# A change to a kernel

A Trainium2 kernel in raw Bass. Each change is traced through the code before it is run; then its result is given, and at the end why.

## The inputs

The reference program's inputs, by name, type and shape:

~~~text
L0_attn_x: float16 [4, 512, 512]
L0_attn_Wq: float16 [512, 512]
L0_attn_Wk: float16 [512, 128]
L0_attn_Wv: float16 [512, 128]
L0_attn_Wo: float16 [512, 512]
L0_ffn_SU_ug: float32 [512]
L0_ffn_SU_dp: float32 [2048]
L0_ffn_Wscale_ug: float32 [4096]
L0_ffn_Wscale_dp: float32 [512]
L0_ffn_W_up: float32 [2048, 512]
L0_ffn_W_gate: float32 [2048, 512]
L0_ffn_W_down: float32 [512, 2048]
L1_attn_Wq: float32 [384, 512]
L1_attn_Wk: float32 [384, 512]
L1_attn_Wv: float32 [384, 512]
L1_attn_Wo: float32 [512, 384]
L1_attn_Wb: float32 [6, 512]
L1_attn_Wa: float32 [6, 512]
L1_attn_Wg: float32 [384, 512]
L1_attn_conv_q: float32 [384, 4]
L1_attn_conv_k: float32 [384, 4]
L1_attn_conv_v: float32 [384, 4]
L1_attn_o_norm_w: float32 [64]
L1_attn_A_log: float32 [6]
L1_attn_dt_bias: float32 [6]
L1_ffn_up_weight: float32 [2048, 512]
L1_ffn_down_weight: float32 [512, 2048]
L1_ffn_up_scale: float32 [2048]
L1_ffn_down_scale: float32 [512]
L1_ffn_output_scale: float32 [1]
~~~

## The kernel

This version passes the check below. Parts that the changes do not touch are left out, as marked.

~~~python
import concourse.bass as bass
from concourse import mybir
from contextlib import ExitStack
F32 = mybir.dt.float32
F16 = mybir.dt.float16
I32 = mybir.dt.int32
ALU = mybir.AluOpType
ACT = mybir.ActivationFunctionType
AX = mybir.AxisListType
P = 128
B, T, D = 4, 512, 512
KT = D // P
TT = T // P
# ... lines 14 to 23 left out
ONE = 1
RAISE = 16.0
def layer0(nc, d, x1_dram):
    ctx = ExitStack()
    with ctx:
# ... lines 29 to 87 left out
        S = {n: sem(n) for n in (
            "turns", "x_in0", "x_in1", "x_in2", "x_in3", "const_in", "w_in0", "w_in1", "dn_in", "proj_in", "scal_in",
            "stats", "mvr", "sd_ready", "rs_ready", "xn_ready", "xnT_ps", "xnT_ready",
            "amax_ready", "amax_all", "pow_a", "pow_b", "suc_ready", "bf1", "bf2", "ug_ps", "ug_hi_ready", "ug_lo_ready",
            "sc_ready", "dbf", "dn_ps", "dn_ready", "init",
            "q_ps", "k_ps", "q_ready", "k_ready", "sa_ps", "max_done", "mT_ps", "qka_ready",
# ... lines 94 to 96 left out
        def settle(eng):
            eng.sem_inc(S["turns"], 1)
# ... lines 99 to 104 left out
        def start(eng, who):
            for n in OWN0[who]:
                eng.sem_inc(S[n], ONE)
        block = ctx.enter_context(nc.Block())
        @block.sync
        def _(sp):
# ... lines 111 to 136 left out
            with sp.Fori(0, B) as b:
                for tt in range(TT):
                    sp.wait_ge(S["x1_ready"], (b * TT + tt - 1 if tt >= 2 else b * TT) + ONE)
                    settle(sp)
# ... lines 141 to 144 left out
                    settle(sp)
                    sp.dma_start(x1_dram[b, tt - 1], x1[:, (tt - 1) % 2, :]).then_inc(S[f"x1_out{(tt - 1) % 2}"], 16)
                sp.wait_ge(S["x1_ready"], b * TT + TT + ONE)
                settle(sp)
# ... lines 149 to 162 left out
        def _(v):
# ... lines 164 to 187 left out
            v.tensor_reduce(amax[:, 0:1], su_raw[:, :], AX.X, ALU.max,
# ... lines 189 to 200 left out
            for c in range(NCH):
# ... lines 202 to 204 left out
                v.tensor_reduce(amax[:, 1 + c:2 + c], w, AX.XY, ALU.max,
# ... lines 206 to 210 left out
                v.tensor_tensor(tp[:, :, 0, :], wp[:, :, 0, :], wp[:, :, 1, :], ALU.add).then_inc(S["bf1"], 1)
# ... lines 212 to 216 left out
                v.tensor_tensor(bout[:, 0:2, :], bfly[:, 0:2, :], bfly[:, 2:4, :], ALU.add).then_inc(S["bf2"], 1)
# ... lines 218 to 236 left out
            src, dst = dn, h
            for lv in range(3):
                a = src[:, :, :].rearrange("p (a s c) n -> p a s (c n)", s=2, c=1 << lv)
                o = dst[:, :, :].rearrange("p (a s c) n -> p a s (c n)", s=2, c=1 << lv)
                if lv:
                    v.wait_ge(S["dbf"], 2 * lv)
                v.tensor_tensor(o[:, :, 0, :], a[:, :, 0, :], a[:, :, 1, :], ALU.add).then_inc(S["dbf"], 1)
                v.tensor_tensor(o[:, :, 1, :], a[:, :, 0, :], a[:, :, 1, :], ALU.subtract).then_inc(S["dbf"], 1)
                src, dst = dst, src
            v.wait_ge(S["dbf"], 6)
            for i in range(0, FT // 2, 2):
                lo, hi = slice(i, i + 2), slice(i + FT // 2, i + FT // 2 + 2)
                v.tensor_tensor(dn[:, lo, :], h[:, lo, :], h[:, hi, :], ALU.add).then_inc(S["dbf"], 1)
                v.tensor_tensor(dn[:, hi, :], h[:, lo, :], h[:, hi, :], ALU.subtract).then_inc(S["dbf"], 1)
            v.sem_inc(S["max_done"], 2)
            def row_max(un, i):
                v.wait_ge(S["sa_ps"], un * SC + i + 1 + ONE)
                qt, j = divmod(i, G)
                v.tensor_reduce(mS[:, qt, 32 * j + DH:32 * j + DH + 1], SA[i % 2][:, :], AX.X,
# ... lines 256 to 264 left out
            def gate_mul(u, t):
                v.wait_ge(S["tanh_ready"], u * 2 + t + 1)
                v.wait_ge(S["h_ready"], u * 2 + t + ONE)
                v.scalar_tensor_tensor(gs[:, :], tg[:, :], 1.0, GB[2 - t][:, :],
                                       ALU.add, ALU.mult).then_inc(S["gs_done"], 1)
# ... lines 270 to 275 left out
            def normalise(u, g):
# ... lines 277 to 282 left out
                v.tensor_tensor(otok[:, :, bass.ds(g * (G * DH), G * DH)].rearrange("p t (j c) -> p t j c", j=G),
                                ob[:, :, :, 0:DH],
                                rl[:, :].rearrange("p (t j c) -> p t j c", t=TT, c=1).to_broadcast([P, TT, G, DH]),
# ... lines 286 to 289 left out
            with v.Fori(0, B) as b:
# ... lines 291 to 317 left out
                for tt in range(TT):
# ... lines 319 to 323 left out
                    v.scalar_tensor_tensor(th[:, tt % 2, :], th[:, tt % 2, :], 1.0, fd[:, tt % 2, :],
                                           ALU.add, ALU.mult).then_inc(S["g2_done"], 1)
# ... lines 326 to 332 left out
                    v.tensor_tensor(x1[:, tt % 2, :], fd[:, tt % 2, :], xres[:, tt % 2, :], ALU.add).then_inc(S["x1_ready"], 1)
        @block.scalar
        def _(a):
# ... lines 336 to 359 left out
            a.sem_inc(S["p_ready"], 2)
# ... lines 361 to 408 left out
        def _(pe):
# ... lines 410 to 439 left out
            pe.sem_inc(S["pv_done"], 4)
# ... lines 441 to 513 left out
            with pe.Fori(0, B) as b:
# ... lines 515 to 530 left out
                settle(pe)
# ... lines 532 to 612 left out
LH = 6
KW = LH * HD
MT = KW // P
NM = 3 * MT
HH = 3
NW1 = 4 * KW + 2 * LH
CONV = 4
BS = 16
NB = P // BS
LEVELS = (4, 5, 6)
# ... lines 623 to 630 stand in the diff
    v = [("bat",), ("ss",)]
    a = [("ba",)] + [("pre", m) for m in range(NM - 2)] + [("vec",)]
    for tt in range(TT):
        a += [("DT", tt, 0), ("DT", tt, 1)]
        a += [("pre", NM - 2 + tt)] if tt < 2 else [("sT",)] if tt == 2 else []
        v += [("KK", tt, 0), ("KK", tt, 1), ("KQ", tt, 0), ("KQ", tt, 1)]
    for tt in range(TT + 1):
        inv, rec = tt < TT, tt > 0
        v += inv * [("X", tt, 4, 0), ("X", tt, 4, 1)]
        v += rec * [("k", tt - 1), ("v", tt - 1), ("S", tt - 1, 0), ("S", tt - 1, 1)]
        v += inv * [("Y", tt, 4, 0), ("Y", tt, 4, 1)]
        v += rec * [("gate", tt - 1)]
        a += (tt > 1) * [("yT", tt - 2)]
# ... lines 644 to 652 stand in the diff
    assert len(a) % 3 == 0
    return {k: n for n, k in enumerate(v)}, {k: n + KT for n, k in enumerate(a)}
def layer1(nc, d, x1_dram, lt_dram, s_dram, t_dram, out_dram):
    VI, AI = bank_order()
    NV, NA = len(VI), len(AI)
    ctx = ExitStack()
    with ctx:
# ... lines 660 to 668 left out
        ident, upto, after, ones = (cmat[:, i, :] for i in range(4))
        corner = sb("corner", [P, len(LEVELS), P])
        blocks = sb("blocks", [P, P])
# ... lines 672 to 678 left out
        wo1 = sb("wo1", [P, MT, D])
# ... lines 680 to 704 left out
        yT = sb("yT", [P, MT, T])
# ... lines 706 to 710 left out
        gcs = sb("gcs", [P, TT, MT])
        sT = sb("sT", [TT * LH, P])
        ssol = sb("ssol", [2 * SYS, 2, BS])
        big = sb("big", [P, 14, LH, P])
# ... lines 715 to 717 left out
        Tm, TTm = [big[:, 12], GT], [big[:, 13], gU]
        tok = sb("tok", [P, 7, KW])
        Rv, Kt, V2, U, o1, t1, gt = (tok[:, i, :] for i in range(7))
        S_ = sb("S_", [P, 2, MT, HD])
        ssS = sb("ssS", [P, MT, HD])
# ... lines 723 to 726 left out
        Tc = [t[:, :].rearrange("p (t h c) -> p t h c", t=TT, h=LH) for t in
              (ca[:, 0:TT * LH * BS], pre[:, 0, CONV - 1:CONV - 1 + TT * LH * BS])]
# ... lines 729 to 736 left out
        l_in, l_s, t_t, prod, t_n = (tokf[0:2 * SYS, i * 2 * BS * BS:(i + 1) * 2 * BS * BS].rearrange(
            "p (s a c) -> p s a c", s=2, a=BS) for i in range(5))
# ... lines 739 to 741 left out
        OWN = {
            "pe": ["v_full", "a_full", "f_full", "down_full", "sq_used"],
            "act": ["a_took", "tanh_c", "tb_r", "ez_r", "lz_r", "gate_t", "osq", "th_r", "r32_r"],
            "dve": ["v_took", "st_r", "mv_r", "rs0_r", "xs_r", "xh_r", "xl_r", "conv", "sil_r", "beta_r", "az_r",
                    "spl_r", "g_r", "small_r", "gcs_r", "kS_r", "V2_r", "ssS_r", "oss_r", "or_r", "y_r", "fd_r", "g2_r",
                    "out_r", "S0_r", "ls_r", "sub", "inv_r"],
            "pool": ["rs_r", "sq_r", "rn_r", "gU_r", "GTm_r", "eye_r", "T0_r", "orn_r", "gw_r", "hid_r"],
            "sp": ["xb_in", "res_in0", "res_in1", "out0", "out1", "s_out", "s_in", "lt_out", "lt_in0", "lt_in1", "t_out", "t_in0", "t_in1"],
        }
        S = {n: sem("l1_" + n) for n in sum(OWN.values(), []) + [
            "const", "w_in0", "w_in1", "wo_in", "up_in", "dn_in", "turns", "m_h", "m_r", "m_a", "m_p", "un_r", "w1h_r", "w1l_r", "up_r", "down_r",
            "pads", "usn_r", "dsc_r", "negA_r", "onw_r"]}
        def settle(eng):
            eng.sem_inc(S["turns"], 1)
        def start(eng, who):
            for n in OWN[who]:
                eng.sem_inc(S[n], ONE + (3 if n in ("v_took", "a_took") else 0))
        def hb(col, n):
            return col.rearrange("p (h c) -> p h c", c=1).to_broadcast([P, col.shape[-1], n])
        def over(mat, n):
            return mat.rearrange("p (h c) -> p h c", h=1).to_broadcast([P, n, P])
# ... lines 763 to 766 left out
        def _(sp):
# ... lines 768 to 773 left out
            for t, n in ((ident16, "ident16"), (cmat, "cmat"), (corner, "corner"), (blocks, "blocks"), (hsel, "hsel"),
# ... lines 775 to 780 left out
            sp.wait_ge(S["up_r"], 1)
            sp.dma_start(dnst, d["downw"]).then_inc(S["dn_in"], 16)
            with sp.Fori(0, B) as b:
                def load_residual(tt):
                    sp.wait_ge(S[f"out{tt % 2}"], (b * 2 + tt // 2) * 16 + ONE)
                    settle(sp)
# ... lines 787 to 789 left out
                def store_matrices(tt):
                    sp.wait_ge(S["v_took"], b * NV + VI["KK", tt, 1] + 1 + 3 + ONE)
                    sp.dma_start(lt_dram[tt, :, 0:P, :].rearrange("h p i -> p h i"), LT[tt]).then_inc(S["lt_out"], 16)
                def load_blocks(pair):
                    sp.wait_ge(S["lt_out"], (b * TT + 2 * pair + 2) * 16 + ONE)
                    for par in range(2):
                        tt = 2 * pair + par
                        sp.dma_start(l_in[par * SYS:(par + 1) * SYS, pair],
                                     bass.AP(lt_dram.tensor, tt * LH * (P + 1) * P,
                                             [[BS * P + BS, SYS], [P, BS], [1, BS]])).then_inc(S[f"lt_in{pair}"], 16)
# ... lines 800 to 805 left out
                for par in range(2):
                    sp.dma_start(ssol[par * SYS:(par + 1) * SYS],
                                 s_dram.rearrange("(s q h) (b i) -> q (h b) s i", s=2, q=2, i=BS)[par]).then_inc(S["s_in"], 16)
# ... lines 809 to 811 left out
                for pair in range(2):
                    sp.wait_ge(S["inv_r"], b * 2 + pair + 1 + ONE)
                    for i, t in enumerate((t_n, t_t)):
                        sp.dma_start(t_dram[i, 2 * pair:2 * pair + 2].rearrange("q s a c -> (q s) a c"), t[:, pair]).then_inc(S["t_out"], 16)
                    sp.wait_ge(S["t_out"], (b * 2 + pair + 1) * 32 + ONE)
                    for i in range(2):
                        sp.dma_start(Tc[i][:, 2 * pair:2 * pair + 2],
                                     bass.AP(t_dram.tensor, (i * TT + 2 * pair) * SYS * BS * BS,
                                             [[BS, P], [NB * BS * BS, 2 * LH], [1, BS]])).then_inc(S[f"t_in{pair}"], 16)
                sp.wait_ge(S["v_took"], b * NV + VI["SU", TT - 1] + 1 + 3 + ONE)
                settle(sp)
                load_x(b + 1)
                for tt in range(TT):
                    sp.wait_ge(S["out_r"], b * TT + tt + 1 + ONE)
                    settle(sp)
# ... lines 827 to 832 left out
        def _(pool):
# ... lines 834 to 846 left out
            def hidden(b, ht):
                n = b * HT + ht
                pool.wait_ge(S["r32_r"], n + 1 + ONE)
                settle(pool)
                pool.tensor_scalar(hid[:, 0, ht, :], r32s[ht % 2][:, :], 1.0, 1.0, ALU.mult, ALU.mult).then_inc(S["hid_r"], 1)
                pool.wait_ge(S["hid_r"], 2 * n + 1 + ONE)
                pool.tensor_tensor(hid[:, 1, ht, :], r32s[ht % 2][:, :], hid[:, 0, ht, :], ALU.subtract).then_inc(S["hid_r"], 1)
            with pool.Fori(0, B) as b:
                for m in range(2 * MT):
                    n = b * 2 * MT + m
                    pool.wait_ge(S["sil_r"], b * NM + m + 1 + ONE)
                    pool.wait_ge(S["sq_used"], n + ONE)
                    pool.tensor_tensor(sqf[:, :], sil[:, ORDER[m], :], sil[:, ORDER[m], :], ALU.mult).then_inc(S["sq_r"], 1)
                def k_norms():
                    pool.wait_ge(S["v_took"], b * NV + VI["ss",] + 1 + 3 + ONE)
                    pool.tensor_tensor(rn, ssq[:, :, LH:], expo[:, 0:TT * LH].rearrange("p (t h) -> p t h", t=TT),
# ... lines 863 to 868 stand in the diff
                    pool.tensor_tensor(gU, over(upto, LH), hb(gg[:, tt, :], P), ALU.mult).then_inc(S["gU_r"], 1)
                    if tt == 1:
                        k_norms()
                    for hf in range(2):
# ... lines 873 to 901 stand in the diff
                    if tt:
                        pool.wait_ge(S["v_took"], b * NV + VI["gate", tt - 1] + 1 + 3 + ONE)
                        pool.tensor_tensor(gt, gt, onw[:, :], ALU.mult).then_inc(S["gw_r"], 1)
                        pool.wait_ge(S["oss_r"], (w - 1) * 2 + 2 + ONE)
                        pool.tensor_tensor(os_[:, 2, :], os_[:, 1, :], expo[:, 0:LH], ALU.pow).then_inc(S["orn_r"], 1)
                rsqrt_var(b + 1)
        @block.vector
        def _(v):
            start(v, "dve")
            def layernorm(n):
# ... lines 912 to 915 left out
                settle(v)
# ... lines 917 to 919 left out
                v.tensor_scalar(rs0[:, :], mv[:, :, 1], 1e-5, XRAISE ** -2, ALU.add, ALU.mult).then_inc(S["rs0_r"], 1)
# ... lines 921 to 931 left out
            for i in range(2):
                v.wait_ge(S[f"w_in{i}"], 16)
                v.tensor_reduce(am[:, 2 * i:2 * i + 1], wst[:, 2 * i:2 * i + 2], AX.XY, ALU.max,
# ... lines 935 to 938 left out
            v.tensor_reduce(am[:, 1:2], usn[:, :], AX.X, ALU.max, apply_absolute_value=True).then_inc(S["m_r"], 1)
# ... lines 940 to 963 left out
            with v.Fori(0, B) as b:
                def take(*key):
                    v.wait_ge(S["v_full"], b * NV + VI[key] + 1 + ONE)
                    return vbank[VI[key] % 3]
                def mats(bk):
                    return bk[:, 0:HH * P].rearrange("p (h c) -> p h c", h=HH)
                def tile_heads(col, tt):
                    return col[:, tt, :]
                def conv(m):
# ... lines 973 to 977 left out
                    for i in range(1, CONV):
                        v.wait_ge(S["conv"], n * CONV + i + ONE)
                        v.scalar_tensor_tensor(c[:, :], src[:, i:i + T], cw[:, cm, i:i + 1], c[:, :], ALU.mult,
                                               ALU.add).then_inc(S["conv"], 1)
                def silu(m):
                    n = b * NM + m
                    v.wait_ge(S["tanh_c"], n + 1 + ONE)
                    v.scalar_tensor_tensor(sil[:, ORDER[m], :], ct[:, :], 1.0, cas[m % 2][:, :], ALU.add, ALU.mult).then_inc(S["sil_r"], 1)
# ... lines 986 to 990 left out
                v.tensor_tensor(z[:, :, :], bk[:, 0:TT * 2 * LH].rearrange("p (t c) -> p t c", t=TT),
                                ab[:, :].rearrange("p (t c) -> p t c", t=1).to_broadcast([P, TT, 2 * LH]),
                                ALU.add).then_inc(S["v_took"], 1)
                v.wait_ge(S["v_took"], b * NV + VI["bat",] + 1 + 3 + ONE)
# ... lines 995 to 1000 left out
                v.tensor_scalar(beta, tb, 0.5, 0.5, ALU.mult, ALU.add).then_inc(S["beta_r"], 1)
                v.wait_ge(S["lz_r"], b + 1 + ONE)
                v.scalar_tensor_tensor(spl, z[:, :, LH:], 0.0, lz, ALU.max, ALU.add).then_inc(S["spl_r"], 1)
                v.wait_ge(S["spl_r"], b + 1 + ONE)
                v.tensor_tensor(gg, spl, negA[:, :].rearrange("p (t c) -> p t c", t=1).to_broadcast([P, TT, LH]),
# ... lines 1006 to 1009 left out
                bk = take("ss")[:, 0:TT * 2 * LH].rearrange("p (t c) -> p t c", t=TT)
                v.tensor_scalar(ssq[:, :, LH:], bk[:, :, LH:], 4e-6, None, ALU.add)
                v.tensor_scalar(ssq[:, :, 0:LH], bk[:, :, 0:LH], 4e-6, float(HD), ALU.add, ALU.mult).then_inc(S["v_took"], 1)
                def matrices(tt):
                    for nm, dst in (("KK", LT[tt]), ("KQ", BT[tt])):
                        for hf in range(2):
# ... lines 1016 to 1021 stand in the diff
                matrices(1)
                v.wait_ge(S["beta_r"], b + 1 + ONE)
                v.wait_ge(S["rn_r"], b + 1 + ONE)
                v.tensor_tensor(br, beta, rn, ALU.mult).then_inc(S["small_r"], 1)
                small(1)
                v.scalar_tensor_tensor(sn, br, -1.0, rn, ALU.mult, ALU.mult).then_inc(S["small_r"], 1)
                v.tensor_scalar(rvs, br, 0.5, None, ALU.mult).then_inc(S["small_r"], 1)
                v.tensor_scalar(e5, ssq[:, :, 0:LH], 1e-5 * HD, None, ALU.mult).then_inc(S["small_r"], 1)
                conv(8)
# ... lines 1031 to 1036 stand in the diff
                v.tensor_tensor(nbg, sn, vec[:, :, 0:LH], ALU.mult).then_inc(S["small_r"], 1)
                for p in range(2):
# ... lines 1039 to 1062 stand in the diff
                    rt = tt - 1
                    w = b * TT + rt
                    def corner_of(lv):
                        for hf in range(2):
                            bk = take("X", tt, lv, hf)
                            for j in range(HH):
                                hh = hf + 2 * j
                                i = v.scalar_tensor_tensor(E[:, hh, :], bk[:, j * P:(j + 1) * P], sn[:, tt, hh:hh + 1],
                                                           corner[:, lv - LEVELS[0], :], ALU.mult, ALU.mult)
                            i.then_inc(S["v_took"], 1)
                    def add_to(dst, src, *key):
                        for hf in range(2):
                            v.tensor_tensor(dst[:, hf:LH:2, :], mats(take(*key, hf)), src[:, hf:LH:2, :],
                                            ALU.add).then_inc(S["v_took"], 1)
                    if inv:
                        corner_of(4)
                    if tt == 1:
                        v.wait_ge(S["t_out"], (b + 1) * 64 + ONE)
                    if rec:
                        v.tensor_tensor(heads(Kt), heads(take("k", rt)[:, 0:KW]), hb(vec[:, rt, LH:2 * LH], HD), ALU.mult).then_inc(S["v_took"], 1)
                        v.tensor_tensor(heads(Rv), heads(take("v", rt)[:, 0:KW]), hb(rvs[:, rt, :], HD), ALU.mult).then_inc(S["v_took"], 1)
                        def every(t, hf):
                            return heads(t)[:, hf:LH:2, :]
                        for hf in range(2):
                            bk = take("S", rt, hf)[:, 0:KW].rearrange("p (i h c) -> p i h c", i=2, h=HH)
                            v.tensor_tensor(every(t1, hf), bk[:, 0], hb(nbg[:, rt, hf:LH:2], HD), ALU.mult).then_inc(S["kS_r"], 1)
                            v.tensor_tensor(every(o1, hf), bk[:, 1], hb(vec[:, rt, hf:LH:2], HD), ALU.mult).then_inc(S["v_took"], 1)
                        v.wait_ge(S["kS_r"], (w + 1) * 2 + ONE)
                        v.tensor_tensor(V2, t1, Rv, ALU.add).then_inc(S["V2_r"], 1)
                    if inv:
                        add_to(T_, T_, "Y", tt, 4)
                    if rec:
                        cur, nxt = rt % 2, (rt + 1) % 2
                        v.wait_ge(S["gcs_r"], (b + 1) * 2 + ONE)
                        v.tensor_tensor(ssS[:, :, :], S_[:, cur, :, :], gcs[:, rt, :].rearrange("p (h c) -> p h c", c=1).to_broadcast([P, MT, HD]),
                                        ALU.mult).then_inc(S["ssS_r"], 1)
                        v.wait_ge(S["gate_t"], w + 1 + ONE)
                        v.scalar_tensor_tensor(gt, gt, 1.0, take("gate", rt)[:, 0:KW], ALU.add, ALU.mult).then_inc(S["v_took"], 1)
                    if inv:
                        corner_of(5)
# ... lines 1103 to 1114 stand in the diff
                        v.tensor_tensor(os_[:, 1, :], os_[:, 0, :], e5[:, rt, :], ALU.add).then_inc(S["oss_r"], 1)
                    if inv:
                        add_to(RT, TT_, "Z", tt)
                    if rec:
                        v.wait_ge(S["orn_r"], w + 1 + ONE)
                        v.tensor_tensor(heads(o1), heads(o1), hb(os_[:, 2, :], HD), ALU.mult).then_inc(S["or_r"], 1)
                        v.wait_ge(S["or_r"], w + 1 + ONE)
# ... lines 1122 to 1124 left out
                for tt in range(TT):
# ... lines 1126 to 1130 left out
                    v.scalar_tensor_tensor(th[:, :], th[:, :], 1.0, fd[:, :], ALU.add, ALU.mult).then_inc(S["g2_r"], 1)
                    v.wait_ge(S["g2_r"], w + 1 + ONE)
                    v.scalar_tensor_tensor(fd[:, :], take("wo", tt)[:, :], 0.5, th[:, :], ALU.mult, ALU.mult).then_inc(S["v_took"], 1)
                    v.wait_ge(S["v_took"], b * NV + VI["wo", tt] + 1 + 3 + ONE)
                    v.wait_ge(S[f"res_in{tt % 2}"], (b * 2 + tt // 2 + 1) * 16 + ONE)
                    v.tensor_tensor(res[:, tt % 2, :], fd[:, :], res[:, tt % 2, :], ALU.add).then_inc(S["out_r"], 1)
                for i in range(NV - VI["wo", TT - 1] - 1):
                    v.tensor_copy(spare[:, :], take("spare", i)[0:2, 0:1]).then_inc(S["v_took"], 1)
        @block.scalar
        def _(a):
            start(a, "act")
            def turn_x(n, kts):
                for kt in kts:
                    a.wait_ge(S["a_full"], n * NA + kt + 1 + ONE)
                    a.activation(xT[:, kt, :, :].rearrange("p a b -> p (a b)"), abank[kt % 3][:, :].bitcast(F16), ACT.Copy).then_inc(S["a_took"], 1)
            turn_x(0, range(KT))
# ... lines 1147 to 1152 left out
            a.activation(up[:, :, :], upst, ACT.Sign).then_inc(S["up_r"], 1)
            a.wait_ge(S["dn_in"], 16)
            a.activation(down[:, :, :], dnst, ACT.Sign).then_inc(S["down_r"], 1)
# ... lines 1156 to 1158 left out
            with a.Fori(0, B) as b:
# ... lines 1160 to 1162 left out
                def hidden(ht):
                    n = b * HT + ht
                    a.wait_ge(S["f_full"], n + 1 + ONE)
                    a.wait_ge(S["hid_r"], (n - 1) * 2 + ONE if ht >= 2 else b * HT * 2 + ONE)
                    if ht < 2:
                        a.wait_ge(S["sil_r"], (b + 1) * NM + ONE)
                    a.activation(r32s[ht % 2][:, :], fbank[ht % 2][:, :], ACT.Relu, scale=usn[:, ht:ht + 1]).then_inc(S["r32_r"], 1)
# ... lines 1170 to 1181 left out
                def three_mats(dst, fn, *key):
                    a.activation(dst[:, key[-1]:LH:2, :], take(*key)[:, 0:HH * P].rearrange("p (h c) -> p h c", h=HH), fn).then_inc(S["a_took"], 1)
                def decays(tt):
                    for hf in range(2):
                        if tt:
                            a.wait_ge(S["v_took"], b * NV + VI["KQ", tt - 1, hf] + 1 + 3 + ONE)
                        three_mats(GT, ACT.Exp, "DT", tt, hf)
                for m in range(5):
                    tanh_conv(m)
                    evict_pre(m + 2)
                    if m == 1:
                        a.wait_ge(S["v_took"], b * NV + VI["bat",] + 1 + 3 + ONE)
# ... lines 1194 to 1200 left out
                decays(0)
                tanh_conv(6)
                evict_pre(7)
                decays(1)
                tanh_conv(7)
                evict_pre(8)
# ... lines 1207 to 1216 stand in the diff
                    a.activation(yT[:, :, rt * P:(rt + 1) * P], take("yT", rt)[:, 0:KW].rearrange("p (m c) -> p m c", m=MT), ACT.Copy).then_inc(S["a_took"], 1)
                for tt in range(TT + 1):
                    inv, rec = tt < TT, tt > 0
                    rt = tt - 1
                    w = b * TT + rt
                    ups = UP_STEP[tt]
                    if tt > 1:
                        evict_y(tt - 2)
                    if rec:
# ... lines 1226 to 1228 left out
                        a.wait_ge(S["v_full"], b * NV + VI["gate", rt] + 1 + ONE)
                        a.activation(gt, vbank[VI["gate", rt] % 3][:, 0:KW], ACT.Tanh, scale=unh[:, :]).then_inc(S["gate_t"], 1)
                    if ups:
                        hidden(ht)
                        ht += 1
                    if inv:
                        three_mats(TTm[tt % 2], ACT.Copy, "TT", tt, 4, 0)
                        three_mats(TTm[tt % 2], ACT.Copy, "TT", tt, 4, 1)
                    if rec:
                        a.activation(U, take("U", rt)[:, 0:KW], ACT.Copy).then_inc(S["a_took"], 1)
                    if ups > 1:
                        hidden(ht)
                        ht += 1
                    if inv:
                        three_mats(TTm[tt % 2], ACT.Copy, "TT", tt, 5, 0)
                        three_mats(TTm[tt % 2], ACT.Copy, "TT", tt, 5, 1)
                    if rec:
                        a.wait_ge(S["v_took"], b * NV + VI["O", rt] + 1 + 3 + ONE)
                        a.activation(t1, o1, ACT.Square).then_inc(S["osq"], 1)
                evict_y(TT - 1)
                for tt in range(TT):
                    w = b * TT + tt
# ... lines 1251 to 1257 stand in the diff
            pe.wait_ge(S["const"], 16 * 12)
            def turn_x(n, kts):
                for kt in kts:
                    pe.wait_ge(S["a_took"], n * NA + kt + 1 + ONE)
                    pe.wait_ge(S["xl_r"], (n + 1) * TT + ONE)
                    bk = abank[kt % 3][:, :].bitcast(F16)
                    for i, t in enumerate((xh, xl)):
                        for tt in range(TT):
                            mm = pe.transpose(bk[:, i * T + tt * P:i * T + (tt + 1) * P], t[:, tt, kt * P:(kt + 1) * P], ident16[:, :])
                    mm.then_inc(S["a_full"], 1)
            turn_x(0, range(KT))
            pe.wait_ge(S["wo_in"], 16)
            pe.wait_ge(S["w1l_r"], KT)
            with pe.Fori(0, B) as b:
                def vfill(*key):
                    pe.wait_ge(S["v_took"], b * NV + VI[key] + 1 + ONE)
                    return vbank[VI[key] % 3]
# ... lines 1275 to 1286 left out
                def up_tile(ht):
                    n = b * HT + ht
                    if ht >= 2:
                        pe.wait_ge(S["r32_r"], n - 1 + ONE)
                    else:
                        pe.wait_ge(S["fd_r"], b * TT + ONE)
                    for kt in range(KT):
                        for i in range(2):
                            mm = pe.matmul(fbank[ht % 2][:, :], up[:, kt, ht * P:(ht + 1) * P], x_half(i, kt),
                                           start=kt == 0 and i == 0, stop=kt == KT - 1 and i == 1)
                    mm.then_inc(S["f_full"], 1)
# ... lines 1298 to 1309 left out
                mm.then_inc(S["v_full"], 1)
                def squares(m):
                    pe.wait_ge(S["sq_r"], b * 2 * MT + m + 1 + ONE)
                    bk = vbank[VI["ss",] % 3]
                    for tt in range(TT):
                        c = tt * 2 * LH + 2 * ORDER[m]
                        mm = pe.matmul(bk[:, c:c + 2], sqf[:, tt * P:(tt + 1) * P], hsel[:, :], start=True, stop=True)
                    mm.then_inc(S["sq_used"], 1)
                    return mm
                for m in range(1, 6):
                    pre_tile(m)
                    if m >= 3:
                        if m == 3:
                            vfill("ss")
# ... lines 1324 to 1333 stand in the diff
                    for i, mat in enumerate((upto, after, ones)):
                        c = tt * 3 * LH + i * LH
                        mm = pe.matmul(bk[:, c:c + LH], mat, gg[:, tt, :], start=True, stop=True)
                mm.then_inc(S["a_full"], 1)
                def head(base, hh, tt):
                    return sil[64 * (hh % 2):64 * (hh % 2) + 64, base + hh // 2, tt * P:(tt + 1) * P]
                def mats(fill, key, lhs, rhs):
                    bk = fill(*key)
                    for j in range(HH):
# ... lines 1343 to 1345 left out
                        else:
                            mm = pe.matmul(bk[:, j * P:(j + 1) * P], lhs(hh), rhs(hh), start=True, stop=True)
                    mm.then_inc(S["v_full" if fill is vfill else "a_full"], 1)
                for tt in range(TT):
                    w = b * TT + tt
                    for hf in range(2):
# ... lines 1352 to 1371 stand in the diff
                    bk = afill("yT", rt)
                    pe.wait_ge(S["y_r"], b * TT + rt + 1 + ONE)
                    for m in range(MT):
                        mm = pe.transpose(bk[:, m * P:(m + 1) * P], o1[:, m * P:(m + 1) * P], ident)
                    mm.then_inc(S["a_full"], 1)
                for tt in range(TT + 1):
                    inv, rec = tt < TT, tt > 0
                    T_, TT_ = Tm[tt % 2], TTm[tt % 2]
                    rt = tt - 1
                    w = b * TT + rt
                    ups = UP_STEP[tt]
                    def product_X(lv):
                        for hf in range(2):
                            if lv == LEVELS[0]:
                                pe.wait_ge(S["T0_r"], (b * TT + tt) * 4 + hf + 1 + ONE)
                            else:
                                pe.wait_ge(S["v_took"], b * NV + VI["Y", tt, lv - 1, hf] + 1 + 3 + ONE)
                            mats(vfill, ("X", tt, lv, hf), lambda hh: LT[tt][:, hh, :], lambda hh: T_[:, hh, :])
                    def product_Y(lv):
                        for hf in range(2):
                            if lv == LEVELS[0]:
                                pe.wait_ge(S["T0_r"], (b * TT + tt) * 4 + 2 + hf + 1 + ONE)
                            else:
                                pe.wait_ge(S["a_took"], b * NA + AI["TT", tt, lv - 1, hf] + 1 + 3 + ONE)
                            pe.wait_ge(S["v_took"], b * NV + VI["X", tt, lv, hf] + 1 + 3 + ONE)
                            mats(vfill, ("Y", tt, lv, hf), lambda hh: TT_[:, hh, :], lambda hh: E[:, hh, :])
                    def turn_T(lv):
                        for hf in range(2):
                            pe.wait_ge(S["v_took"], b * NV + VI["Y", tt, lv, hf] + 1 + 3 + ONE)
                            mats(afill, ("TT", tt, lv, hf), lambda hh: T_[:, hh, :], None)
                    if inv:
                        product_X(4)
                    if rec:
                        for nm, base in (("k", MT), ("v", 2 * MT)):
                            bk = vfill(nm, rt)
                            for m in range(MT):
                                mm = pe.transpose(bk[:, m * P:(m + 1) * P], sil[:, base + m, rt * P:(rt + 1) * P], ident)
                            mm.then_inc(S["v_full"], 1)
                        if rt:
                            turn_y(rt - 1)
                        if rt:
                            pe.wait_ge(S["v_took"], b * NV + VI["SU", rt - 1] + 1 + 3 + ONE)
                        else:
                            pe.wait_ge(S["S0_r"], b + 1 + ONE)
                        for hf in range(2):
                            bk = vfill("S", rt, hf)
                            for i, base in enumerate((MT, 0)):
                                for j in range(HH):
                                    mm = pe.matmul(bk[:, (i * HH + j) * HD:(i * HH + j + 1) * HD], head(base, hf + 2 * j, rt),
                                                   S_[64 * hf:64 * hf + 64, rt % 2, j, :], start=True, stop=True)
                            mm.then_inc(S["v_full"], 1)
                    if inv:
                        product_Y(4)
                    if rec:
                        rk = slice(rt * P, (rt + 1) * P)
                        bk = vfill("gate", rt)
                        three(bk[:, 0:KW], lambda i, kt: xT[:, kt, i, rk], lambda j, kt: w1[:, j, kt, 3 * KW:4 * KW]).then_inc(S["v_full"], 1)
                    if ups:
                        up_tile(ht)
# ... lines 1431 to 1444 stand in the diff
                    if inv:
                        product_Y(5)
                    if rec:
                        bk = vfill("O", rt)
                        pe.wait_ge(S["a_took"], b * NA + AI["U", rt] + 1 + 3 + ONE)
# ... lines 1450 to 1455 stand in the diff
                            mm = pe.matmul(bk[q:q + 64, (hh // 2) * HD:(hh // 2 + 1) * HD], Kt[:, hh * HD:(hh + 1) * HD],
# ... lines 1457 to 1464 stand in the diff
                            mats(vfill, ("Z", tt, hf), lambda hh: E[:, hh, :], lambda hh: TT_[:, hh, :])
                for tt in range(TT):
                    w = b * TT + tt
                    if tt < 2:
                        pe.wait_ge(S["r32_r"], (b + 1) * HT + ONE)
                    else:
                        pe.wait_ge(S["fd_r"], w - 1 + ONE)
                    pe.wait_ge(S["hid_r"], (b + 1) * HT * 2 + ONE)
                    for ht in range(HT):
                        for i in range(2):
                            mm = pe.matmul(fbank[tt % 2][:, :], hid[:, i, ht, tt * P:(tt + 1) * P], down[:, ht, :],
                                           start=ht == 0 and i == 0, stop=ht == HT - 1 and i == 1)
                    mm.then_inc(S["down_full"], 1)
                    if tt == 0:
                        turn_y(TT - 1)
                    bk = vfill("wo", tt)
                    pe.wait_ge(S["a_took"], b * NA + AI["yT", TT - 1] + 1 + 3 + ONE)
# ... lines 1482 to 1488 stand in the diff
    import numpy as np
    c = np.ascontiguousarray
    def rows(a):
        return a.reshape(-1, P, a.shape[-1]).transpose(1, 0, 2)
    def cols(a):
        return c(a.reshape(-1, P).T)
# ... lines 1495 to 1531 left out
    o["blocks"] = c((i // BS == j // BS).astype(np.float32))
# ... lines 1533 to 1542 left out
def kernel(**inputs):
# ... lines 1544 to 1554 left out
    ti = nc.dram_tensor("t_scratch", (2, TT, SYS, BS, BS), F32, kind="Internal").ap()
# ... lines 1556 to 1559 left out
~~~

## The check

Each version is built for the chip and then run in the instruction-level simulator with its race detector on. The run must end, and the outputs must be finite and agree with the reference within bounds. A version can fail by a data race, a semaphore race, a deadlock, NaN or inf, wrong values, a read of memory that it has not written, or a refusal by the build. The simulator fills memory that was never written with NaN and refuses most reads of bytes that still belong to an earlier tile. The race detector takes semaphore waits and drains, with what follows from them, as order. Queue order serves between TensorE's matmuls and transposes, except in the row-tile case below; on another engine it does not order a compute instruction's write after an earlier compute instruction's read, whatever the distance. It also counts as data races, when nothing orders them, two engines on one PSUM bank and 32-partition quadrant, reads included; two matmuls from different row tiles of one tiling mode into one bank and quadrant; and two Pool instructions in which different Q7 cores both read or both write the same 16 partitions, the cores being counted from each operand's start partition. A wait on an engine's compute instruction covers its earlier compute instructions. Most reads of SBUF or PSUM bytes last written under another tensor's name are refused, padding included.

## Change 1, to the kernel above

~~~diff
--- before.py
+++ after.py
@@ -623,8 +623,10 @@
 SYS = LH * NB
 ORDER = (3, 4, 5, 0, 1, 2, 6, 7, 8)
 UP_HEAD = 2
-UP_MID = 9
-UP_STEP = (2, 1, 1, 1, 0)
+UP_EARLY = 4
+UP_MID = 11
+TURNS = ((), (0,), (1,), (2, 3))
+UP_STEP = (0, 1, 1, 1, 0)
 HT = 2048 // P
 XRAISE, WRAISE = 64.0, 128.0
 def bank_order():
@@ -644,9 +646,11 @@
         a += inv * [("TT", tt, 4, 0), ("TT", tt, 4, 1)]
         a += rec * [("U", tt - 1)]
         v += inv * [("X", tt, 5, 0), ("X", tt, 5, 1), ("Y", tt, 5, 0), ("Y", tt, 5, 1)]
-        v += rec * [("O", tt - 1), ("SU", tt - 1)]
+        v += rec * [("O", tt - 1)]
         a += inv * [("TT", tt, 5, 0), ("TT", tt, 5, 1)]
-        v += inv * [("X", tt, 6, 0), ("X", tt, 6, 1), ("Z", tt, 0), ("Z", tt, 1)]
+        v += inv * [("X", tt, 6, 0), ("X", tt, 6, 1)]
+        v += rec * [("SU", tt - 1)]
+        v += inv * [("Z", tt, 0), ("Z", tt, 1)]
     v += [("wo", tt) for tt in range(TT)]
     v += [("spare", i) for i in range(-len(v) % 3)]
     a += [("yT", TT - 1)] + [("xT", k) for k in range(KT)]
@@ -863,6 +867,15 @@
                                        ALU.pow).then_inc(S["rn_r"], 1)
                 for tt in range(TT):
                     w = b * TT + tt
+                    if tt == TT - 1:
+                        settle(pool)
+                        pool.memset(t_t.rearrange("p s a c -> p (s a c)"), 0.0).then_inc(S["eye_r"], 1)
+                        pool.wait_ge(S["eye_r"], b * 3 + 1 + ONE)
+                        settle(pool)
+                        for slot in range(2):
+                            pool.memset(t_t[:, slot].rearrange("p a c -> p (a c)")[:, ::BS + 1], 1.0).then_inc(S["eye_r"], 1)
+                        for ht in range(UP_HEAD + UP_EARLY):
+                            hidden(b, ht)
                     if tt:
                         pool.wait_ge(S["a_full"], b * NA + AI["DT", tt - 1, 1] + 1 + ONE)
                     pool.wait_ge(S["g_r"], b + 1 + ONE)
@@ -873,29 +886,28 @@
                         pool.wait_ge(S["a_took"], b * NA + AI["DT", tt, hf] + 1 + 3 + ONE)
                         s = slice(hf, LH, 2)
                         pool.tensor_tensor(GT[:, s, :], GT[:, s, :], over(upto, HH), ALU.mult).then_inc(S["GTm_r"], 1)
-                settle(pool)
-                pool.memset(t_t.rearrange("p s a c -> p (s a c)"), 0.0).then_inc(S["eye_r"], 1)
-                pool.wait_ge(S["eye_r"], b * 3 + 1 + ONE)
-                settle(pool)
-                for slot in range(2):
-                    pool.memset(t_t[:, slot].rearrange("p a c -> p (a c)")[:, ::BS + 1], 1.0).then_inc(S["eye_r"], 1)
-                for ht in range(UP_HEAD + UP_MID):
+                for ht in range(UP_HEAD + UP_EARLY, UP_HEAD + UP_MID):
                     hidden(b, ht)
                 ht = UP_HEAD + UP_MID
+                def onto_diagonal(tt):
+                    if tt % 2 == 0:
+                        pool.wait_ge(S[f"t_in{tt // 2}"], (b + 1) * 32 + ONE)
+                    if tt == 1:
+                        pool.wait_ge(S["v_took"], b * NV + VI["KQ", TT - 1, 1] + 1 + 3 + ONE)
+                    if tt >= 2:
+                        pool.wait_ge(S["v_took"], b * NV + VI["Z", tt - 2, 1] + 1 + 3 + ONE)
+                    for i, dst in enumerate((Tm, TTm)):
+                        for hf in range(2):
+                            s = slice(hf, LH, 2)
+                            pool.tensor_tensor(dst[tt % 2][:, s, :].rearrange("p h (c j) -> p h c j", c=NB),
+                                               Tc[i][:, tt, s, :].rearrange("p h (c j) -> p h c j", c=1).to_broadcast([P, HH, NB, BS]),
+                                               blocks[:, :].rearrange("p (h c j) -> p h c j", h=1, c=NB).to_broadcast([P, HH, NB, BS]),
+                                               ALU.mult).then_inc(S["T0_r"], 1)
+                onto_diagonal(0)
                 for tt in range(TT + 1):
                     w = b * TT + tt
-                    if tt < TT:
-                        if tt % 2 == 0:
-                            pool.wait_ge(S[f"t_in{tt // 2}"], (b + 1) * 32 + ONE)
-                        if tt >= 2:
-                            pool.wait_ge(S["v_took"], b * NV + VI["Z", tt - 2, 1] + 1 + 3 + ONE)
-                        for i, dst in enumerate((Tm, TTm)):
-                            for hf in range(2):
-                                s = slice(hf, LH, 2)
-                                pool.tensor_tensor(dst[tt % 2][:, s, :].rearrange("p h (c j) -> p h c j", c=NB),
-                                                   Tc[i][:, tt, s, :].rearrange("p h (c j) -> p h c j", c=1).to_broadcast([P, HH, NB, BS]),
-                                                   blocks[:, :].rearrange("p (h c j) -> p h c j", h=1, c=NB).to_broadcast([P, HH, NB, BS]),
-                                                   ALU.mult).then_inc(S["T0_r"], 1)
+                    if tt + 1 < TT:
+                        onto_diagonal(tt + 1)
                     for _ in range(UP_STEP[tt]):
                         hidden(b, ht)
                         ht += 1
@@ -1016,6 +1028,24 @@
                             v.wait_ge(S["GTm_r"], (b * TT + tt) * 2 + hf + 1 + ONE)
                             v.tensor_tensor(dst[:, hf:LH:2, :], mats(take(nm, tt, hf)), GT[:, hf:LH:2, :],
                                             ALU.mult).then_inc(S["v_took"], 1)
+                def invert_blocks(pair):
+                    v.wait_ge(S["s_in"], (b + 1) * 32 + ONE)
+                    v.wait_ge(S["eye_r"], (b + 1) * 3 + ONE)
+                    v.wait_ge(S[f"lt_in{pair}"], (b + 1) * 32 + ONE)
+                    v.tensor_tensor(l_s[:, pair], l_in[:, pair],
+                                    ssol[:, pair, :].rearrange("p (j i) -> p j i", j=1).to_broadcast([2 * SYS, BS, BS]),
+                                    ALU.mult).then_inc(S["ls_r"], 1)
+                    v.wait_ge(S["ls_r"], b * 2 + pair + 1 + ONE)
+                    for i in range(1, BS):
+                        n = ((b * 2 + pair) * (BS - 1) + i - 1) * 2
+                        v.wait_ge(S["sub"], n + ONE)
+                        v.tensor_tensor(prod[:, pair, 0:i, 0:i], t_t[:, pair, 0:i, 0:i],
+                                        l_s[:, pair, 0:i, i:i + 1].rearrange("p j c -> p c j").to_broadcast([2 * SYS, i, i]),
+                                        ALU.mult).then_inc(S["sub"], 1)
+                        v.wait_ge(S["sub"], n + 1 + ONE)
+                        v.tensor_reduce(t_t[:, pair, 0:i, i], prod[:, pair, 0:i, 0:i], AX.X, ALU.add).then_inc(S["sub"], 1)
+                    v.wait_ge(S["sub"], (b * 2 + pair + 1) * (BS - 1) * 2 + ONE)
+                    v.tensor_copy(t_n[:, pair], t_t[:, pair].rearrange("p c a -> p a c")).then_inc(S["inv_r"], 1)
                 matrices(0)
                 conv(7)
                 silu(6)
@@ -1031,6 +1061,7 @@
                 silu(7)
                 matrices(2)
                 silu(8)
+                invert_blocks(0)
                 matrices(3)
                 v.wait_ge(S["a_took"], b * NA + AI["vec",] + 1 + 3 + ONE)
                 small(4)
@@ -1039,24 +1070,7 @@
                     v.tensor_copy(gcs[64 * p:64 * p + 64, :, :], vec[64 * p:64 * p + 64, :, 2 * LH + p:3 * LH:2]).then_inc(S["gcs_r"], 1)
                 v.memset(S_[:, 0, :, :], 0.0).then_inc(S["S0_r"], 1)
                 small(5)
-                v.wait_ge(S["s_in"], (b + 1) * 32 + ONE)
-                v.wait_ge(S["eye_r"], (b + 1) * 3 + ONE)
-                for pair in range(2):
-                    v.wait_ge(S[f"lt_in{pair}"], (b + 1) * 32 + ONE)
-                    v.tensor_tensor(l_s[:, pair], l_in[:, pair],
-                                    ssol[:, pair, :].rearrange("p (j i) -> p j i", j=1).to_broadcast([2 * SYS, BS, BS]),
-                                    ALU.mult).then_inc(S["ls_r"], 1)
-                    v.wait_ge(S["ls_r"], b * 2 + pair + 1 + ONE)
-                    for i in range(1, BS):
-                        n = ((b * 2 + pair) * (BS - 1) + i - 1) * 2
-                        v.wait_ge(S["sub"], n + ONE)
-                        v.tensor_tensor(prod[:, pair, 0:i, 0:i], t_t[:, pair, 0:i, 0:i],
-                                        l_s[:, pair, 0:i, i:i + 1].rearrange("p j c -> p c j").to_broadcast([2 * SYS, i, i]),
-                                        ALU.mult).then_inc(S["sub"], 1)
-                        v.wait_ge(S["sub"], n + 1 + ONE)
-                        v.tensor_reduce(t_t[:, pair, 0:i, i], prod[:, pair, 0:i, 0:i], AX.X, ALU.add).then_inc(S["sub"], 1)
-                    v.wait_ge(S["sub"], (b * 2 + pair + 1) * (BS - 1) * 2 + ONE)
-                    v.tensor_copy(t_n[:, pair], t_t[:, pair].rearrange("p c a -> p a c")).then_inc(S["inv_r"], 1)
+                invert_blocks(1)
                 for tt in range(TT + 1):
                     inv, rec = tt < TT, tt > 0
                     T_, TT_ = Tm[tt % 2], TTm[tt % 2]
@@ -1103,12 +1117,12 @@
                         add_to(T_, T_, "Y", tt, 5)
                     if rec:
                         v.tensor_tensor(o1, take("O", rt)[:, 0:KW], o1, ALU.add).then_inc(S["v_took"], 1)
+                    if inv:
+                        corner_of(6)
+                    if rec:
                         v.wait_ge(S["ssS_r"], w + 1 + ONE)
                         v.tensor_tensor(S_[:, nxt, :, :], take("SU", rt)[:, 0:MT * HD].rearrange("p (h c) -> p h c", h=MT), ssS[:, :, :],
                                         ALU.add).then_inc(S["v_took"], 1)
-                    if inv:
-                        corner_of(6)
-                    if rec:
                         v.wait_ge(S["osq"], w + 1 + ONE)
                         v.tensor_reduce(os_[:, 0, :], heads(t1), AX.X, ALU.add).then_inc(S["oss_r"], 1)
                         v.wait_ge(S["oss_r"], w * 2 + 1 + ONE)
@@ -1207,10 +1221,10 @@
                 decays(2)
                 a.activation(sT[:, :], take("sT")[0:TT * LH, 0:P], ACT.Copy).then_inc(S["a_took"], 1)
                 tanh_conv(8)
+                for ht in range(UP_HEAD + UP_EARLY):
+                    hidden(ht)
                 decays(3)
-                for ht in range(UP_HEAD):
-                    hidden(ht)
-                for ht in range(UP_HEAD, UP_HEAD + UP_MID):
+                for ht in range(UP_HEAD + UP_EARLY, UP_HEAD + UP_MID):
                     hidden(ht)
                 ht = UP_HEAD + UP_MID
                 def evict_y(rt):
@@ -1251,7 +1265,7 @@
                     a.wait_ge(S["fd_r"], w + 1 + ONE)
                     a.wait_ge(S["v_took"], b * NV + VI["wo", tt - 1] + 1 + 3 + ONE if tt else b * NV + 3 + ONE)
                     a.activation(th[:, :], fd[:, :], ACT.Tanh, scale=0.5).then_inc(S["th_r"], 1)
-                    turn_x(b + 1, [tt])
+                    turn_x(b + 1, TURNS[tt])
         @block.tensor
         def _(pe):
             start(pe, "pe")
@@ -1324,10 +1338,9 @@
                         squares(m - 3)
                 squares(3)
                 pre_tile(6)
+                pe.wait_ge(S["up_r"], 1)
+                up_tile(0)
                 squares(4)
-                squares(5)
-                pe.wait_ge(S["sq_used"], (b + 1) * 2 * MT + ONE)
-                pe.sem_inc(S["v_full"], 1)
                 bk = afill("vec")
                 pe.wait_ge(S["g_r"], b + 1 + ONE)
                 for tt in range(TT):
@@ -1352,20 +1365,24 @@
                         bk = afill("DT", tt, hf)
                         pe.wait_ge(S["gU_r"], w + 1 + ONE)
                         pe.matmul(bk[:, 0:HH * P], after, gU[:, hf:LH:2, :], start=True, stop=True).then_inc(S["a_full"], 1)
+                    if tt == 0:
+                        up_tile(1)
+                        squares(5)
+                        pe.wait_ge(S["sq_used"], (b + 1) * 2 * MT + ONE)
+                        pe.sem_inc(S["v_full"], 1)
                     for nm, base in (("KK", MT), ("KQ", 0)):
                         for hf in range(2):
                             mats(vfill, (nm, tt, hf), lambda hh: head(MT, hh, tt), lambda hh: head(base, hh, tt))
                     if tt < 2:
                         pre_tile(NM - 2 + tt)
-                        if tt == 0:
-                            pe.wait_ge(S["up_r"], 1)
-                        up_tile(tt)
                     if tt == 2:
                         bk = afill("sT")
                         pe.wait_ge(S["small_r"], b * 5 + 2 + ONE)
                         pe.transpose(bk[0:TT * LH, 0:P], sn.rearrange("p t h -> p (t h)"), ident).then_inc(S["a_full"], 1)
-                pe.wait_ge(S["down_r"], 1)
-                for ht in range(UP_HEAD, UP_HEAD + UP_MID):
+                        pe.wait_ge(S["down_r"], 1)
+                        for ht in range(UP_HEAD, UP_HEAD + UP_EARLY):
+                            up_tile(ht)
+                for ht in range(UP_HEAD + UP_EARLY, UP_HEAD + UP_MID):
                     up_tile(ht)
                 ht = UP_HEAD + UP_MID
                 def turn_y(rt):
@@ -1431,14 +1448,14 @@
                         ht += 1
                     if inv:
                         turn_T(4)
+                    if inv:
+                        product_X(5)
                     if rec:
                         bk = afill("U", rt)
                         pe.wait_ge(S["V2_r"], w + 1 + ONE)
                         for hh in range(LH):
                             mm = pe.matmul(bk[:, hh * HD:(hh + 1) * HD], RT[:, hh, :], V2[:, hh * HD:(hh + 1) * HD], start=True, stop=True)
                         mm.then_inc(S["a_full"], 1)
-                    if inv:
-                        product_X(5)
                     if ups > 1:
                         up_tile(ht)
                         ht += 1
@@ -1450,6 +1467,10 @@
                         for hh in range(LH):
                             mm = pe.matmul(bk[:, hh * HD:(hh + 1) * HD], BT[rt][:, hh, :], U[:, hh * HD:(hh + 1) * HD], start=True, stop=True)
                         mm.then_inc(S["v_full"], 1)
+                    if inv:
+                        turn_T(5)
+                        product_X(6)
+                    if rec:
                         bk = vfill("SU", rt)
                         for hh in range(LH):
                             q = 64 * (hh % 2)
@@ -1457,8 +1478,6 @@
                                            U[:, hh * HD:(hh + 1) * HD], start=True, stop=True)
                         mm.then_inc(S["v_full"], 1)
                     if inv:
-                        turn_T(5)
-                        product_X(6)
                         for hf in range(2):
                             pe.wait_ge(S["a_took"], b * NA + AI["TT", tt, 5, hf] + 1 + 3 + ONE)
                             pe.wait_ge(S["v_took"], b * NV + VI["X", tt, 6, hf] + 1 + 3 + ONE)
@@ -1482,7 +1501,7 @@
                     for m in range(MT):
                         mm = pe.matmul(bk[:, :], yT[:, m, tt * P:(tt + 1) * P], wo1[:, m, :], start=m == 0, stop=m == MT - 1)
                     mm.then_inc(S["v_full"], 1)
-                    turn_x(b + 1, [tt])
+                    turn_x(b + 1, TURNS[tt])
                 for i in range(NV - VI["wo", TT - 1] - 1):
                     pe.transpose(vfill("spare", i)[0:2, 0:P], hsel[:, :], ident).then_inc(S["v_full"], 1)
 def host_layout(i):
~~~

### Trace

1. The hunks in order.
- Constants: `UP_EARLY = 4`, `UP_MID = 11`, `TURNS`, `UP_STEP = (0, 1, 1, 1, 0)`.
- `bank_order`: `SU` moves behind the `X` level 6 fills, which changes the vbank indices.
- Pool: the `t_t` memsets and six `hidden` calls move to the head of `tt == 3`. The diagonal products become `onto_diagonal`, one tile ahead. They touch GT, gU, big 12 and 13, and `T0_r`.
- Vector: `invert_blocks(0)` moves before `matrices(3)`, and `corner_of(6)` before the `SU` take.
- Scalar: `hidden` 0..5 goes before `decays(3)`. `turn_x` follows `TURNS`.
- Tensor: `up_tile` 0, 1 and 2..5 move, `squares(5)` is delayed, and `product_X(5)`, `turn_T(5)` and `product_X(6)` are reordered.

2. Counts. Tiles: 2 + 11 + (0+1+1+1+0) = 16 = HT. Before, it was 2 + 9 + 5 = 16. Pool, Scalar and Tensor all use range(0,6), range(6,13), then 13, 14, 15 at tt = 1, 2, 3. No entry of `UP_STEP` exceeds 1, so the `ups > 1` branches are idle. `TURNS` covers kt 0,1,2,3 once and in order, so the `a_full` and `a_took` totals hold.

3. Does each bank order match its users? Fills of v for tt = 1 end X5,X5,Y5,Y5,O,X6,X6,SU,Z,Z. Tensor issues `product_X(5)`, `product_Y(5)`, O, `product_X(6)`, SU, Z. Vector takes Y5, O, `corner_of(6)`, SU, Z. They agree. At tt = 0 the rec parts vanish, and at tt = 4 only O, SU remain of this tail. For a the order is TT4, U, TT5. Tensor does `turn_T(4)`, X5 (a v fill), U, `turn_T(5)`, so this agrees too. At tt = 1 to 3 SU reuses the bank of O, three fills back, and O is taken first.

4. Can the early X5 or X6 hurt E, T_ or TT_? `corner_of(6)` writes E after a full X6, which Tensor issued after `product_Y(5)`, the reader of E. The PSUM and TensorE pages of the Trainium skill say that matmuls complete in program order. X6 and `turn_T(5)` wait for the `Y` level 5 takes, so T_ is final. After the TT4 evictions, which `product_Y(5)` waits for, Scalar overwrites TT_ only from a full TT5, later than `product_Y(5)`. SU still reads Kt and U before the next iteration: its k transposes follow SU, and Vector rewrites Kt only after them.

5. Does the delayed `squares(5)` close a circle? Pool's m = 5 product waits `sq_used` for n = 5, which `squares(4)` meets before `vec`. Pool then goes on to gU(0) without waiting for `squares(5)`. DT(0) can therefore run, and `squares(5)` needs only `sq_r` 6. The `v_full` increment for `ss` still precedes KK(0,0). `up_tile(0)` waits for `up_r` and for `fd_r` of the previous batch, both independent of this chain. fbank[0] and fbank[1] are free by that `fd_r` wait.

6. Walk the new head for batch 0. Tensor at tt = 2 does DT, KK, KQ, sT, then `up_tile(2)` waits for `r32_r` of tile 0. Scalar's order is `decays(2)`, sT, `tanh_conv(8)`, hidden 0..5. Hidden 0 waits for nine `sil_r`, and `silu(8)` stands after `matrices(2)` and before `invert_blocks(0)`. `matrices(2)` needs GTm(2), which Pool gives before its tt = 3 head. Hidden 2 waits for both hid increments of tile 0, and Pool reaches hidden(0) after its memsets, before waiting for DT(2,1). Tensor frees tiles 2..5 the same way, then DT(3) waits for gU(3), issued after Pool's hidden(5). Scalar's `decays(3)` follows its hidden 5. No edge points back.

7. Can `invert_blocks(0)` starve? It needs `eye_r` = 3, which Pool gives at the start of tt = 3; it needs `lt_in0`, from LT(0) and LT(1). It also needs `s_in`, from sT, which Scalar evicts before `decays(3)`. If sync placed `store_matrices(3)` before the `s_in` DMAs, this would be a circle. Those calls are in left-out lines on both sides of the `ssol` loads, so their order is not printed. `load_blocks(pair)` and separate `lt_in` semaphores fit a split by pairs, with three omitted lines after the loads. No printed line shows a circle.

8. Is the early memset of `t_t` ordered after old users? `t_t` covers floats 1024..1535 of tok, which is V2 and U of the previous batch. Pool has passed this batch's `a_full` for DT(1,1), so Tensor's old reads of V2 and U are complete. Scalar's `a_took` of DT(2,1) covers its old U writes. The diagonals wait for `eye_r` b*3+1. Both start at partition 0, so the same cores own the same partitions.

9. Does the early first pair collide elsewhere? Pair 1 of l_in, l_s, prod, t_t and t_n is disjoint in the free dimension from pair 0. The DMA out of pair 0 can run beside `invert_blocks(1)` without shared bytes. Tc lands in ca and pre[:,0]: `inv_r` follows `silu(8)`, which waits for the last `tanh_c`, so conv and Scalar reads are finished. `t_out` still totals 64 before Vector reuses tok at tt = 1.

10. What does `t_in0` no longer cover? Tm[1] is GT and TTm[1] is gU, and `matrices(3)` now comes after `inv_r` 1. Tile 1 would overwrite GT while Vector reads it, but `VI["KQ", TT - 1, 1]` is waited for at tt == 1. gU's last reader, DT(3,1), is covered by Pool's own `a_took` waits for GTm(3). Tile 0 uses big 12 and 13, distinct from GT and gU.

11. Tiles 2 and 3: `onto_diagonal(2)` at Pool tt = 1 waits for Z(0,1), and `onto_diagonal(3)` at tt = 2 for Z(1,1). Vector takes Z(1,1) before waiting for `orn_r` of w = 1, and `orn_r` of the step before has been issued in Pool's tt = 1. The gate product of step 1 comes after `onto_diagonal(3)`, but Z(1,1) does not need it. `T0_r` stays at four per tile in tile order.

12. hid and r32s. The first new write of hid follows f_full of this batch, and therefore the old `down` matmuls. r32s writes keep the `sil_r` gate and the pool gate. Aliases of hid are not printed.

13. xT for the next batch is turned later than before, after this batch's gate and up tiles. At tt = 3, kt 3 needs the bank of kt 0, evicted at tt = 1. `th` for tt = 3 precedes Scalar's last two turns and does not depend on them.

14. Weighing: the riskiest new access is Pool's write of GT for tile 1 against Vector's `matrices(3)`, closed by the `KQ` wait. The residual risk is the unprinted sync order around `s_in`, then an unseen alias of hid. The forecast is that the version passes.

Verdict before the run: it passes the check (chance of passing: 86 in 100).

### Result

The version passed the check.

## Why change 1 passed

A near version failed with a data race:

~~~text
RaceCondition: Single-core race (core 0)
WRITE(big) without proper synchronization with prior op READ(big) which is DVE instruction #1166, but this WRITE is only synchronized with DVE instructions through #1165.
Prior Instruction I-3850 : DVE TensorTensor wait:S[l1_v_full]>=R[DVE_tmp_3847] out=[dt.float32@big_set+5376:[[10752, 128], [256, 3], [1, 128]]] in=[dt.float32@vbank1_set:[[512, 128], [1, 384]], dt.float32@big_set+7680:[[10752, 128], [256, 3], [1, 128]]] op=AluOpType.mult  update:S[l1_v_took]++1
[cut]
~~~

From that version to this one:

~~~diff
--- before.py
+++ after.py
@@ -893,4 +893,6 @@
                     if tt % 2 == 0:
                         pool.wait_ge(S[f"t_in{tt // 2}"], (b + 1) * 32 + ONE)
+                    if tt == 1:
+                        pool.wait_ge(S["v_took"], b * NV + VI["KQ", TT - 1, 1] + 1 + 3 + ONE)
                     if tt >= 2:
                         pool.wait_ge(S["v_took"], b * NV + VI["Z", tt - 2, 1] + 1 + 3 + ONE)
~~~

Vector now runs `invert_blocks(0)` before `matrices(3)`, so pair 0's `inv_r` no longer implies that the last products with GT are done. Sync can then load Tc for pair 0 and satisfy `t_in0`. Pool then builds tile 1 in `Tm[1]`, which is GT (`Tm, TTm = [big[:, 12], GT], [big[:, 13], gU]`). `matrices(3)` may still be reading GT.

The added wait closes this: `pool.wait_ge(S["v_took"], b * NV + VI["KQ", TT - 1, 1] + 1 + 3 + ONE)`. `KQ(3,1)` is Vector's last reader of GT before tile 1 is built there, and a wait on it covers the earlier ones.

The near version lacks only that wait. Its message names a Vector `mult` that reads vbank1 and `big_set+7680` and updates `l1_v_took`. The offset is 10 × 768 floats. The fills are numbered 2 + 4·tt + hf for KK and 4 + 4·tt + hf for KQ, so bank 1 with hf = 0 fits `KQ(3,0)`, fill 16. That pairing, with Pool's tile 1 multiply as the writer, is likely, since the message does not name the writer.

In the kernel before the change, both pairs were inverted after `matrices(3)`, so `t_in0` carried the order. The rule comes from the check and the message: a write after another engine's read needs a wait that covers the read.

The trace in hindsight. The forecast was right, and step 10 decided it by naming GT, the moved `matrices(3)` and the wait.

Step 6 has one false phrase: Pool reaches hidden(0) "before waiting for DT(2,1)". At tt = 2, hf = 1, Pool had already waited for `a_took` of DT(2,1). Only the later `a_full` wait on the same fill stands behind the `hidden` calls. The circle stays open either way, because `decays(2)` precedes Scalar's hidden tiles.

Step 7 rested on left-out sync lines. The pass settles that no circle arises around `s_in`. Step 12 left an alias of `hid` unseen, and the pass shows no race there in the simulator. Neither is settled for the chip.

To carry over. When work that produces a semaphore is moved ahead of other instructions on its engine, find each aliased buffer whose reuse relied on that semaphore and check that a wait now covers the last reader left behind.
